# A change to a kernel

A Trainium2 kernel in raw Bass. Each change is traced through the code before it is run; then its result is given, and at the end why.

## The inputs

The reference program's inputs, by name, type and shape:

~~~text
x: float32 [2, 2048, 512]
ctx_1024: float32 [2, 77, 512]
L0_attn_Wz: float32 [4, 512, 128]
L0_attn_bz: float32 [4, 128]
L0_attn_Wh: float32 [4, 512, 128]
L0_attn_bh: float32 [4, 128]
L0_attn_Wg: float32 [512, 512]
L0_attn_bg: float32 [512]
L0_xattn_Wq: float32 [512, 512]
L0_xattn_bq: float32 [512]
L0_xattn_Wk: float32 [512, 512]
L0_xattn_bk: float32 [512]
L0_xattn_Wv: float32 [512, 512]
L0_xattn_bv: float32 [512]
L0_xattn_Wo: float32 [512, 512]
L0_xattn_bo: float32 [512]
L0_ffn_gate_W: float32 [512, 4]
L0_ffn_gate_b: float32 [4]
L0_ffn_W1: float32 [4, 512, 512]
L0_ffn_b1: float32 [4, 512]
L0_ffn_g1: float32 [4, 512]
L0_ffn_be1: float32 [4, 512]
L0_ffn_W2: float32 [4, 512, 512]
L0_ffn_b2: float32 [4, 512]
L0_ffn_g2: float32 [4, 512]
L0_ffn_be2: float32 [4, 512]
~~~

## The kernel

This version passes the check below. Parts that the changes do not touch are left out, as marked.

~~~python
from contextlib import ExitStack
import numpy as np
import concourse.bass as bass
from concourse import mybir
F32, F32R, I32 = mybir.dt.float32, mybir.dt.float32r, mybir.dt.int32
ACT = mybir.ActivationFunctionType
ALU = mybir.AluOpType
AX = mybir.AxisListType
P = 128
B, S, D = 2, 2048, 512
T = B * S
KC = D // P
CH = 512
TPC = CH // P
NCH = T // CH
NT = T // P
CPB = S // CH
NH, DH = 16, 32
HPG = P // DH
SK = 77
# ... lines 21 to 24 left out
NE = 4
EPS = 1e-5
MASKED = 2.0 ** 99
Q_SCALE = -float(DH) ** -0.5
NSLOT = 2 * T // P + NE - 1
REG = (T // P + NE + 2) * P
EARLY_CH = NCH - 4
EARLY = 2 * EARLY_CH * TPC - (NE - 1)
# ... lines 33 to 39 stand in the diff
ROW_BZ, ROW_BH, ROW_BG, ROW_BQ, ROW_BK, ROW_G1, ROW_BE1 = 0, 4, 8, 12, 16, 20, 36
NROWS = 52
TABW = NE * REG // P
def need(engine, semaphore, value):
    if isinstance(value, int) and value <= 0:
        return
    engine.wait_ge(semaphore, value)
def need_alone(engine, semaphore, value, passed):
    need(engine, semaphore, value)
    engine.sem_inc(passed, 1)
def decoder_layer(nc, io, out, scratch_kind="Internal"):
    ctx = ExitStack()
    with ctx:
        def sb(name, shape, dt):
            return ctx.enter_context(nc.sbuf_tensor(name, shape, dt))
        def sem(name):
            return ctx.enter_context(nc.semaphore(name))
        def sems(names):
            return [sem(n) for n in names.split()]
# ... lines 59 to 62 left out
        slots_d = dram("slot_table", [NE * REG, 2], I32)
# ... lines 64 to 70 left out
        R = sb("operands", [P, 136 * KB_], F32R)
        F = sb("rows", [P, 64 * KB_], F32)
        def r_at(kb, n):
            return R[:, int(kb * KB_):int(kb * KB_) + n]
        def f_at(kb, n):
            return F[:, int(kb * KB_):int(kb * KB_) + n]
# ... lines 77 to 87 left out
        ring = f_at(0, 3 * TPC * D).rearrange("p (r j f) -> p r j f", r=3, j=TPC)
# ... lines 89 to 100 left out
        tab0 = f_at(18, TABW * 2).bitcast(I32).rearrange("p (n w) -> p n w", w=2)
        x1T, qT, outT = (w_at(kb) for kb in (0, 32, 99.25))
        last_hi = r_at(24, KC * CH).rearrange("p (m t) -> p m t", m=KC)
        last_lo = [r_at(kb, 2 * CH).rearrange("p (m t) -> p m t", m=2) for kb in (131.25, 4)]
# ... lines 105 to 109 left out
        pb = [f_at(32 + 5 * i, TPC * GK).rearrange("p (j g) -> p j g", j=TPC) for i in range(2)]
        xf = f_at(50, TPC * D).rearrange("p (j f) -> p j f", j=TPC)
        base = f_at(58, 2 * D).rearrange("p (i f) -> p i f", i=2)
        xfT = f_at(42, TPC * KC * P).rearrange("p (j k t) -> p j k t", j=TPC, k=KC)
        bo_rows = f_at(62, D)
        weights = r_at(8, 4 * NE * KC * D).rearrange("p (e w a k f) -> p e w a k f", e=NE, w=2, a=2, k=KC)
        xT = r_at(0, 2 * KC * P).rearrange("p (a k t) -> p a k t", a=2, k=KC)
        hTc = r_at(4, 2 * KC * P).rearrange("p (a k t) -> p a k t", a=2, k=KC)
# ... lines 118 to 123 stand in the diff
        y2 = [f_at(kb, D) for kb in (42, 44)]
        ident = sb("ident", [P, P], F32)
        before = sb("before", [P, P], F32)
# ... lines 127 to 130 left out
        tok_i = sb("token_ints", [P, TPC], I32)
# ... lines 132 to 150 left out
        kth = sb("kth_of", [P, 2, TPC, NE], F32)
        counts = sb("counts", [P, TPC + 1, NE], F32)
# ... lines 153 to 158 stand in the diff
        plan_e = sb("plan_experts", [P, NSLOT + 3], I32)
        plan_row = sb("plan_rows", [P, NSLOT], I32)
        plan_around = sb("plan_arounds", [P, (NSLOT + 1) // 2], I32)
# ... lines 162 to 165 left out
        tile_int = sb("tile_ints", [P, PLANNED], I32)
        total = sb("expert_totals", [P, NE], F32)
        total_i = sb("expert_total_ints", [P, NE], I32)
        tiles = sb("expert_tiles", [P, NE], F32)
        taken = sb("expert_tiles_taken", [P, NE], F32)
        first = sb("expert_first_tile", [P, NE], F32)
        jump = sb("expert_row_jump", [P, NE], F32)
        gix = [sb(f"gather_rows{i}", [P, 1], I32) for i in range(2)]
# ... lines 174 to 200 left out
        (const_ready, prow_in, ptr_done, pcol_ready, ctx_in, wk_in, wv_in, wz_in, wh_in, wg_in, bv_in,
         w_hi, w_lo, ctxT_done, ctxT_hi, ctxT_lo, k_done, k_hi, k_lo, v_done, v_ready, v_hi, v_lo,
         zero_out, vb_out, kzero, pool_step, dve_passed, pool_passed) = sems(
# ... lines 204 to 206 left out
        (x_in, ln1_stat, ln1_aggr, ln1_eps, ln1_rstd, xn_ready, a_t_done, xnT_hi, a_t_read, z_done,
         h_done, z_ready, b_ready, a_ready, h_ready, carry_ready, hT_hi, hT_lo, g_done, gate_ready, gh_ready,
         x1_out, ln2_stat, ln2_aggr, ln2_eps, ln2_rstd, split_hi, split_lo, split_out) = sems(
# ... lines 210 to 212 left out
        (consts_done, tok_ready, gw_in, bo_in, x1_in, vb_in, mask_ready, x1n_ready, x1b_ready, b_t_done, x1T_hi, b_t_read,
         mm_done, mm_read, qT_hi, s_done, s_read, shift_ready, p_rec, p_ready, pT_hi, outT_hi,
         ln3_stat, ln3_aggr, ln3_eps, ln3_rstd, xf_ready, base_scaled, base_ready, route, route_exp,
         scattered, scattered_aside, prefill_ready, prefill_out) = sems(
# ... lines 217 to 219 left out
            "scattered scattered_aside prefill_ready prefill_out")
        (b1_in, b2_in, g2_in, be2_in, tail_gate_done, tail_gate_read, tail_pos_done, tail_pos_read, plan, plan_ready, experts_ready, cx_done, cx_hi, cx_lo, primed, m1_filled, m1_done,
         ch_done, relu_done, hh_ready, hl_ready, m2_filled, m2_done, c1_stat, c1_aggr, c2_stat, c2_aggr, c_eps, c_rstd,
         nm_ready, n1_ready, scale_ready, v2_ready, wb_ready, y2_ready) = sems(
            "b1_in b2_in g2_in be2_in tail_gate_done tail_gate_read tail_pos_done tail_pos_read plan plan_ready experts_ready cx_done cx_hi cx_lo primed m1_filled m1_done "
            "ch_done relu_done hh_ready hl_ready m2_filled m2_done c1_stat c1_aggr c2_stat c2_aggr c_eps c_rstd "
# ... lines 226 to 232 stand in the diff
        xf_out = [sem(f"xf_out{i}") for i in range(TPC)]
        base_out = [sem(f"base_out{i}") for i in range(2)]
        def t_group(c):
            return 0 if isinstance(c, int) and c == 0 else 8 * c - 4
        def tg_group(c):
            return 8 * (NCH - 1) + 4 if isinstance(c, int) and c == NCH - 1 else 8 * c + 8
# ... lines 239 to 265 left out
        def last_in_bank(order, c, name):
            before_c = c - 1 if isinstance(c, int) else 1 if len(groups_of(order, 1)) == len(order) else 2
            own = groups_of(order, c)
            at = index_in(order, c, name)
            older = [] if isinstance(c, int) and c < 0 else groups_of(order, before_c)
            row = older + own[:at]
            same = [i for i, (_, bank) in enumerate(row) if bank == own[at][1]]
# ... lines 273 to 277 left out
        def slot3(c):
            return ring[:, (c + NCH) % 3] if isinstance(c, int) else ring[:, bass.ds((c + NCH) % 3, 1)].rearrange(
                "p r j f -> p (r j) f")
        def out_part(c, a, m):
            if isinstance(c, int) and c == NCH - 1:
                return last_hi[:, m, :] if a == HI else last_lo[m // 2][:, m % 2, :]
            return outT[:, a, m, :]
        def expert_at(engine, i):
            return engine.value_load(plan_e[0:1, bass.ds(i, 1)], min_val=0, max_val=NE - 1)
# ... lines 287 to 299 stand in the diff
                    tile(n, u, around[u:u + 5], NSLOT)
            for i in range(NSLOT - 5, NSLOT):
                if i % 2 == 0:
                    around = experts_around(engine, i // 2)
                tile(i // 2, i % 2, around[i % 2:i % 2 + 5], NSLOT - 1 - i)
# ... lines 305 to 308 left out
        def _(sp):
            for name, row, n in (("L0_attn_bz", ROW_BZ, 4), ("L0_attn_bh", ROW_BH, 4)):
                sp.dma_start(prow[row:row + n, :], io[name]).then_inc(prow_in, 16)
            for name, row in (("L0_attn_bg", ROW_BG), ("L0_xattn_bq", ROW_BQ), ("L0_xattn_bk", ROW_BK)):
                sp.dma_start(prow[row:row + KC, :], io[name].rearrange("(k p) -> k p", p=P)).then_inc(prow_in, 16)
            for name, row in (("L0_ffn_g1", ROW_G1), ("L0_ffn_be1", ROW_BE1)):
# ... lines 315 to 331 left out
            sp.dma_start(xf_d[T:T + P, :], zeros_r[:, 0:D].bitcast(F32)).then_inc(zero_out, 16)
            sp.dma_start(out[T:T + P, :], zeros_r[:, 0:D].bitcast(F32)).then_inc(zero_out, 16)
# ... lines 334 to 347 left out
            sp.wait_ge(prefill_ready, 1)
            sp.dma_start(slots_d.rearrange("(p n) w -> p n w", p=P), tab0[:, :, :]).then_inc(prefill_out, 16)
# ... lines 350 to 397 left out
            late = EARLY_CH * CH
            sp.dma_start(xf_d[late:T, :], io["x"].rearrange("b s f -> (b s) f")[late:T, :]).then_inc(xf_filled, 16)
# ... lines 400 to 415 left out
            def store_base(c, j, rows=None):
                t = 4 * c + j
                need(sp, base_ready, t + 1)
                sp.dma_start(out_v[t] if isinstance(t, int) else out_v[bass.ds(t, 1)].rearrange("n p f -> p (n f)"),
                             base[:, j % 2] if rows is None else rows).then_inc(base_out[j % 2], 16)
# ... lines 421 to 433 left out
            sp.wait_ge(xf_filled, 16)
# ... lines 435 to 439 left out
            with sp.Fori(2, CPB) as c:
                b_chunk(c)
            b_chunk(CPB)
            with sp.Fori(CPB + 1, NCH - 2) as c:
# ... lines 444 to 450 left out
                sp.wait_ge(w_in[s], 16)
                sp.sem_inc(experts_ready, 1)
# ... lines 453 to 471 stand in the diff
            sp.wait_ge(b_t_done, t_num(last, f"p3{U - 1}") + 1)
            load_rows(b2_rows, "L0_ffn_b2", b2_in)
# ... lines 474 to 477 left out
            for i in range(2):
                sp.wait_ge(base_out[i], 16 * 2 * last)
# ... lines 480 to 490 left out
            for i in range(2):
# ... lines 492 to 502 stand in the diff
                last = None
# ... lines 504 to 698 left out
            def positions(c, at, name, totals=False):
                mm_free(at, name)
                pe.wait_ge(route, NROUTE * c + ROUTE_COUNTED)
# ... lines 702 to 817 left out
            def rows_in(n, u):
                i = 2 * n + u
                pe.wait_ge(gathered[u], 16 * (n + 1))
# ... lines 821 to 843 left out
            def c_tile(n, u, experts, after):
                i = 2 * n + u
                early = i if isinstance(i, int) else FRONT
# ... lines 847 to 849 left out
                if early == 0:
                    pe.wait_ge(b_t_read, t_num(tail, "xf3") + 1)
                    prime(m2_bank[0])
                    gate_products(tail_bank, tail, range(TPC)).then_inc(tail_gate_done, 1)
# ... lines 854 to 859 left out
                if early == 0:
                    pe.wait_ge(tail_gate_read, 1)
                    pe.wait_ge(route, NROUTE * last + ROUTE_COUNTED)
                    position_products(tail_bank, True).then_inc(tail_pos_done, 1)
            last, tail = NCH - 1, NCH
# ... lines 865 to 868 left out
            pe.wait_ge(plan_ready, 1)
# ... lines 870 to 872 left out
            pe.wait_ge(mm_read, mm_num(tail, "o3") + 1)
# ... lines 874 to 878 left out
            pe.wait_ge(mm_read, mm_num(tail, "r") + 1)
            tiles_of(pe, c_tile)
        @block.scalar
        def _(act):
# ... lines 883 to 893 left out
            for m in range(KC):
                act.wait_ge(k_done, m + 1)
                for hl in range(HPG):
                    rows = slice(hl * DH, (hl + 1) * DH)
                    nc.scalar.activation(kblk[rows, HI, :, m, hl * SK:(hl + 1) * SK],
                                         z_bank[m % 2][rows, 0:B * SK].rearrange("p (b s) -> p b s", b=B),
                                         ACT.Identity, bias=pcol[rows, ROW_BK + m:ROW_BK + m + 1]).then_inc(k_hi, 1)
# ... lines 901 to 983 left out
            def route_weights(c):
                act.wait_ge(route, NROUTE * c + ROUTE_SHIFTED)
# ... lines 986 to 1095 left out
            def hidden(i, e):
                act.wait_ge(ch_done, i + 1)
                for k in range(KC):
                    at = slice(k * P, (k + 1) * P)
                    nc.scalar.activation(ch_bank[:, at], ch_bank[:, at], ACT.Relu,
                                         scale=pcol[:, bass.ds(e * KC + (ROW_G1 + k), 1)],
                                         bias=pcol[:, bass.ds(e * KC + (ROW_BE1 + k), 1)]).then_inc(relu_done, 1)
                need(act, m2_done, i)
# ... lines 1104 to 1109 stand in the diff
            def hidden_norm(i, u):
                act.wait_ge(nm_ready, i + 1)
# ... lines 1112 to 1114 left out
            def c_tile(n, u, experts, after):
                i = 2 * n + u
                early = i if isinstance(i, int) else FRONT
                if after >= 2:
                    fill_first(i + 2, u, experts[4])
                if early < 2:
                    hidden(i, experts[2])
                    act.wait_ge(primed, 3 + early)
                fill_second(i, u, experts[2])
                if early >= 2:
                    hidden(i, experts[2])
                if early == 0:
                    act.wait_ge(b_t_done, t_num(NCH, "xf3") + 1)
                    for j in range(TPC):
                        act.wait_ge(xf_out[j], 16 * NCH)
                    act.dma_start(be2_rows, io["L0_ffn_be2"].rearrange("e f -> (e f)").partition_broadcast(P).rearrange(
# ... lines 1131 to 1137 stand in the diff
                if after >= 1:
                    hidden_norm(i + 1, 1 - u)
                if after >= 3:
                    rows_hi(i + 3, 1 - u)
                if 1 <= early < 3:
                    base_in_place(NCH - 1, early + 1)
# ... lines 1144 to 1146 left out
            act.wait_ge(plan_ready, 1)
# ... lines 1148 to 1162 left out
        def _(dve):
# ... lines 1164 to 1183 left out
            for m in range(KC):
                for hl in range(HPG):
                    dve.wait_ge(k_hi, HPG * m + hl + 1)
                    rows = slice(hl * DH, (hl + 1) * DH)
                    keys = slice(hl * SK, (hl + 1) * SK)
                    V.scalar_tensor_tensor(kblk[rows, LO, :, m, keys],
# ... lines 1190 to 1192 left out
                                           ALU.add, ALU.subtract).then_inc(k_lo, 1)
# ... lines 1194 to 1207 left out
            def ln1_apply(c):
                dve.wait_ge(ln1_rstd, c + 1)
                need(dve, a_t_done, t_group(c - 1) + 4 if not (isinstance(c, int) and c == 0) else 0)
                for j in range(TPC):
                    V.tensor_scalar(xn[:, j, :], xr(c, j), mv1[:, j, 0:1], rs1[:, j:j + 1],
                                    ALU.subtract, ALU.mult).then_inc(xn_ready, 1)
# ... lines 1214 to 1223 left out
            def recurrence(c, m):
# ... lines 1225 to 1228 left out
                V.scalar_tensor_tensor(zb[:, m % 2, :], h_bank[m % 2], pcol[:, ROW_BH + m:ROW_BH + m + 1],
                                       za[:, m % 2, :], ALU.add, ALU.mult).then_inc(b_ready, 1)
                dve.wait_ge(b_ready, n + 1)
                V.tensor_scalar(za[:, m % 2, :], za[:, m % 2, :], -1.0, 1.0, ALU.mult, ALU.add).then_inc(a_ready, 1)
                dve.wait_ge(a_ready, n + 1)
                need(dve, carry_ready, n - 3)
                V.tensor_tensor_scan(hT[:, m, :], za[:, m % 2, :], zb[:, m % 2, :], carry_at(c, m, 0),
                                     ALU.mult, ALU.add).then_inc(h_ready, 1)
# ... lines 1237 to 1241 left out
            def x1_rows(c, j):
                g = tg_group(c) + j
                dve.wait_ge(a_t_done, g + 1)
                V.tensor_tensor(xr(c, j), t_bank[j % 2], xr(c, j), ALU.add).then_inc(a_t_read, 1)
# ... lines 1246 to 1255 left out
            def gated(c, m):
                dve.wait_ge(gate_ready, 4 * c + m + 1)
                V.tensor_tensor(ghT[:, m, :], gate[:, m % 2, :], hT[:, m, :], ALU.mult).then_inc(gh_ready, 1)
            def a_chunk(c, first=False, ahead=2):
# ... lines 1260 to 1282 left out
                    if ahead >= 2 and m == 2:
                        ln1_stats(c + 2)
# ... lines 1285 to 1295 stand in the diff
                dve.wait_ge(v_done, b + 1)
                V.tensor_tensor(v_rows[0:SK, b, :], h_bank[b][0:SK, :], bv_rows[0:SK], ALU.add).then_inc(v_ready, 1)
# ... lines 1298 to 1312 left out
            V.scalar_tensor_tensor(wq[:, LO], raw[3], Q_SCALE, wq[:, HI].bitcast(F32), ALU.mult,
                                   ALU.subtract).then_inc(w_lo, 1)
# ... lines 1315 to 1323 left out
            def x1_rows_n(c):
# ... lines 1325 to 1328 left out
                for j in range(TPC):
                    t = 4 * c + j
                    V.tensor_scalar(x1n[:, j, :], slot3(c)[:, j, :], mean2[:, bass.ds(t, 1)], rs2[:, bass.ds(t, 1)],
                                    ALU.subtract, ALU.mult).then_inc(x1n_ready, 1)
# ... lines 1333 to 1336 left out
            def q_lo(c, m):
                dve.wait_ge(qT_hi, 4 * c + m + 1)
                V.scalar_tensor_tensor(qT[:, LO, m, :], mb(c - 1, f"q{m}"), pcol[:, ROW_BQ + m:ROW_BQ + m + 1],
                                       qT[:, HI, m, :].bitcast(F32), ALU.add, ALU.subtract).then_inc(mm_read, 1)
# ... lines 1341 to 1361 left out
            def x2_rows(c, at, j):
# ... lines 1363 to 1365 left out
                V.tensor_tensor(slot3(c)[:, j, :], mb(at, f"o{j}"), slot3(c)[:, j, :], ALU.add).then_inc(mm_read, 1)
# ... lines 1367 to 1375 left out
            def ln3_apply(c, at, j):
                dve.wait_ge(ln3_rstd, 2 * c + j // 2 + 1)
                if j % 2 == 0:
                    need(dve, base_ready, 4 * (c - 1) + j + 2)
                    V.tensor_scalar_add(base_scale[:, j:j + 2], rs3[:, j:j + 2], 1.0)
                    V.scalar_tensor_tensor(base_shift[:, j:j + 2], mv3[:, j:j + 2, 0], -1.0, rs3[:, j:j + 2], ALU.mult,
                                           ALU.mult).then_inc(base_scaled, 1)
# ... lines 1383 to 1385 left out
                V.tensor_scalar(xf[:, j, :], slot3(c)[:, j, :], mv3[:, j, 0:1], rs3[:, j:j + 1],
                                ALU.subtract, ALU.mult).then_inc(xf_ready, 1)
            def xf_features(c, at, j):
                dve.wait_ge(b_t_done, t_num(at, f"xf{j}") + 1)
                V.tensor_copy(xfT[:, j].rearrange("p k t -> p (k t)"), tb(at, f"xf{j}")).then_inc(b_t_read, 1)
# ... lines 1391 to 1403 left out
            def choose(c, at):
                step = Steps(c)
# ... lines 1406 to 1410 left out
                own = gs[:, :, :].unsqueeze(3).to_broadcast([P, TPC, NE, NE])
# ... lines 1412 to 1419 left out
            def count(c):
                step = Steps(c, ROUTE_CHOSEN)
# ... lines 1422 to 1436 left out
            def weigh(c):
                step = Steps(c, ROUTE_SHIFTED)
# ... lines 1439 to 1442 left out
                step(V.tensor_reduce(grec[:, 0, :], gexp[:, 1], AX.X, ALU.add))
                step(V.reciprocal(grec[:, 1, :], grec[:, 0, :]))
                step(V.tensor_tensor(gexp[:, 1], gexp[:, 1], grec[:, 1, :].unsqueeze(2).to_broadcast([P, TPC, NE]),
                                     ALU.mult))
                step(V.tensor_tensor(kth[:, :], is_k[:, :], gexp[:, 1].unsqueeze(1).to_broadcast([P, 2, TPC, NE]),
                                     ALU.mult))
                step(V.tensor_reduce(kval[:, 0], kth[:, :, :, :], AX.X, ALU.add))
                assert step.n == ROUTE_WEIGHED
            def slots(c, at, name="r", aside=0):
                step = Steps(c, ROUTE_WEIGHED)
                if at is None:
                    dve.wait_ge(tail_pos_read, 1)
                else:
                    dve.wait_ge(mm_read, mm_num(at, name) + 1)
                step(V.tensor_tensor(kth[:, :], is_k[:, :], pos[:, :, :].unsqueeze(1).to_broadcast([P, 2, TPC, NE]),
                                     ALU.mult))
                step(V.tensor_reduce(kval[:, 1], kth[:, :, :, :], AX.X, ALU.add))
                if not aside:
                    need(dve, scattered, 16 * 2 * TPC * min(c, NCH - 2) if isinstance(c, int) else 16 * 2 * TPC * c)
# ... lines 1462 to 1467 stand in the diff
            class Plan:
                n = 0
# ... lines 1470 to 1473 left out
            plan_step = Plan()
            def expert_tiles(add):
                plan_step(V.tensor_scalar(total_i[:, :], total[:, :], float(add), None, ALU.add))
                plan_step(V.tensor_scalar(total_i[:, :], total_i[:, :], P.bit_length() - 1, None, ALU.arith_shift_right))
                plan_step(V.tensor_copy(tiles[:, :], total_i[:, :]))
            def first_tiles():
                plan_step(V.memset(first[:, 0:1], 0.0))
                for e in range(1, NE):
# ... lines 1482 to 1496 stand in the diff
                    plan_step(V.tensor_scalar(tile_ge[:, e - 1, 0:count], number, first[:, e:e + 1], None, ALU.is_ge))
                    plan_step(V.scalar_tensor_tensor(rows, tile_ge[:, e - 1, 0:count], jump[:, e - 1:e], rows,
                                                     ALU.mult, ALU.add))
            def plan_experts(at, count):
                experts, rows = tile_e[:, 0:count], tile_row[:, 0:count]
                plan_step(V.tensor_tensor(experts, tile_ge[:, 0, 0:count], tile_ge[:, 1, 0:count], ALU.add))
                plan_step(V.tensor_tensor(experts, experts, tile_ge[:, 2, 0:count], ALU.add))
                plan_step(V.tensor_copy(plan_e[:, at:at + count], experts))
                plan_step(V.tensor_copy(plan_row[:, at:at + count], rows))
            def plan_early(part):
                if part == 0:
                    plan_step(V.tensor_copy(tile_no[:, :], tile_int[:, :]))
                    expert_tiles(0)
                    first_tiles()
                if part == 1:
                    plan_bases(EARLY, None)
                    plan_rows(EARLY)
                if part == 2:
                    plan_experts(0, EARLY)
                    plan_step(V.tensor_scalar(taken[:, :], first[:, :], -1.0, float(EARLY), ALU.mult, ALU.add))
                    plan_step(V.tensor_scalar(taken[:, :], taken[:, :], 0.0, None, ALU.max))
                    plan_step(V.tensor_tensor(taken[:, :], taken[:, :], tiles[:, :], ALU.min))
                    dve.sem_inc(plan_ready, 1)
# ... lines 1520 to 1531 left out
            def pack_plan(part):
# ... lines 1533 to 1540 left out
                if part == 1:
                    dve.sem_inc(plan_ready, 1)
            def b_turn(c, back=True, back2=True, totals=False, planned=False):
# ... lines 1544 to 1571 left out
                if back:
# ... lines 1573 to 1576 left out
                if back:
                    xf_features(c - 1, c, 0)
                max_scores(c, 3, 0)
                if back:
                    xf_features(c - 1, c, 1)
# ... lines 1582 to 1600 stand in the diff
                out_lo(c, 2)
                max_scores(c + 1, 0, 1)
# ... lines 1603 to 1613 stand in the diff
                if back:
                    choose(c - 1, c)
                out_lo(c, 3)
# ... lines 1617 to 1622 stand in the diff
                invert_sums(c, 1)
                x2_rows(c - 1, c, 1)
# ... lines 1625 to 1628 left out
                out_lo(c, 0)
                pT_lo_part(c, 1, (0, 1))
# ... lines 1631 to 1636 stand in the diff
                weigh(c - 2)
                out_lo(c, 1)
                max_scores(c, 3, 1)
                slots(c - 2, c)
                pT_lo_part(c, 2, (0, 1))
                invert_sums(c, 3)
                pT_lo_part(c, 2, (2,))
                x2_rows(c - 1, c, 3)
                xf_features(c - 1, c, 0)
                ln3_pair(c - 1, 1)
                xf_features(c - 1, c, 1)
# ... lines 1648 to 1651 left out
                pT_lo_part(c, 3, (2,))
                xf_features(c - 1, c, 2)
                rows_lo(0, 0)
                out_lo(c, 3)
                xf_features(c - 1, c, 3)
                gate_bias(c)
                choose(c - 1, c)
                count(c - 1)
            x1_rows_n(0)
            for j in range(TPC):
# ... lines 1662 to 1668 left out
            for m in range(KC):
                q_lo(0, m)
# ... lines 1671 to 1688 left out
            def statistics(i, which, src, ready, stat):
                need_alone(dve, ready, i + 1, dve_passed)
                V.bn_stats(c_st[:, which, :], src).then_inc(stat, 1)
            def moments(i, which, stat, aggr):
                need_alone(dve, stat, i + 1, dve_passed)
                V.bn_aggr(c_mv[:, which, :], c_st[:, which, :]).then_inc(aggr, 1)
            def add_eps(i, first, second):
                if first:
                    dve.wait_ge(c1_aggr, i + 2)
                if second:
# ... lines 1699 to 1707 stand in the diff
                                       ALU.mult).then_inc(nm_ready, 1)
            def hidden_lo(i):
# ... lines 1710 to 1712 left out
            def out_scale(n, u, e):
                i = 2 * n + u
                dve.wait_ge(c_rstd, i + 3)
                V.tensor_tensor(c_a[:, 0:1], c_rs[:, 1:2], tile_slots[:, bass.ds(i, 1), 1].bitcast(F32),
                                ALU.mult).then_inc(scale_ready, 1)
                V.scalar_tensor_tensor(v2, m2_bank[u], c_mv[:, 1, 0:1], row_of(g2_rows, e), ALU.subtract,
                                       ALU.mult).then_inc(v2_ready, 1)
            def out_rows(n, u):
# ... lines 1721 to 1723 left out
                V.tensor_copy(six[u][:, :], tile_slots[:, bass.ds(i, 1), 0]).then_inc(six_ready, 1)
                dve.wait_ge(v2_ready, i + 1)
                dve.wait_ge(wb_ready, i + 1)
                V.scalar_tensor_tensor(y2[u], v2, c_a[:, 0:1], wb_bank, ALU.mult, ALU.add).then_inc(y2_ready, 1)
            def c_tile(n, u, experts, after):
                i = 2 * n + u
                last = (n, 0) if u else (n - 1, 1)
                early = i if isinstance(i, int) else FRONT
                if early == 1:
                    dve.wait_ge(tail_pos_done, 1)
                    shifted_positions(tail_bank, True).then_inc(tail_pos_read, 1)
                if early >= 1:
                    statistics(i - 1, 1, m2_bank[1 - u], m2_done, c2_stat)
                    moments(i - 1, 1, c2_stat, c2_aggr)
# ... lines 1738 to 1744 stand in the diff
                    out_scale(*last, experts[1])
                hidden_lo(i)
                if early == 0:
# ... lines 1748 to 1751 left out
                if early >= 1:
# ... lines 1753 to 1756 left out
                if after >= 3:
                    rows_lo(i + 3, 1 - u)
                if early == 2:
                    weigh(NCH - 1)
                if early == 3:
                    slots(NCH - 1, None)
                if 4 <= early < 9:
                    plan_late(early - 4)
                if 9 <= early < 11:
                    pack_plan(early - 9)
            last, tail = NCH - 1, NCH
            last_turn(last)
            for j in range(2):
                x2_rows(last, tail, j)
            ln3_pair(last, 0)
            weigh(last - 1)
            x2_rows(last, tail, 2)
            for j in range(2):
                ln3_apply(last, tail, j)
# ... lines 1776 to 1781 stand in the diff
            rows_lo(1, 1)
            statistics(0, 0, m1_bank[0], m1_done, c1_stat)
            moments(0, 0, c1_stat, c1_aggr)
            add_eps(-1, True, False)
            for j in range(2):
                xf_features(last, tail, j)
            norm_shift(0)
            for j in range(2, TPC):
                xf_features(last, tail, j)
# ... lines 1791 to 1799 stand in the diff
            add_eps(i + 1, False, True)
            out_scale(i // 2, i % 2, expert_at(dve, i))
            out_rows(i // 2, i % 2)
        @block.gpsimd
        def _(pool):
            G = nc.gpsimd
            G.memset(half[:, :], -0.5)
            G.memset(causal[:, :], 0.0)
            G.memset(before[:, :], 1.0)
            G.memset(ones[:, :], 1.0)
            G.memset(tie[:, :, :], 0.0)
            for e in range(NE):
# ... lines 1812 to 1818 stand in the diff
                            pattern=[[-1, P]], channel_multiplier=1).then_inc(const_ready, 1)
            for e in range(1, NE):
                G.memset(tie[:, e, 0:e], 1.0)
            G.affine_select(out=causal[:, :], in_=causal[:, :], compare_op=ALU.is_ge, fill=MASKED, base=0,
                            pattern=[[-1, SK]], channel_multiplier=1)
            G.affine_select(out=before[:, :], in_=before[:, :], compare_op=ALU.is_gt, fill=0.0, base=0,
                            pattern=[[1, P]], channel_multiplier=-1).then_inc(consts_done, 1)
            def ln1_pow(c):
                pool.wait_ge(ln1_eps, c + 1)
                need(pool, xn_ready, 4 * c)
                G.tensor_tensor(rs1[:, :], ve1[:, :], half[:, 0:TPC], ALU.pow).then_inc(ln1_rstd, 1)
            def ln2_pow(c):
                t = bass.ds(4 * c, 4)
                pool.wait_ge(ln2_eps, c + 1)
                G.tensor_tensor(rs2[:, t], ve2[:, t], half[:, 0:TPC], ALU.pow).then_inc(ln2_rstd, 1)
# ... lines 1834 to 1841 left out
            def add_bo(c):
                for j in range(TPC):
                    need_alone(pool, x1n_ready, 4 * c + j + 1, pool_passed)
                    G.tensor_tensor(slot3(c)[:, j, :], slot3(c)[:, j, :], bo_rows, ALU.add).then_inc(x1b_ready, 1)
            def normalise(c, m):
                pool.wait_ge(p_rec, 4 * c + m + 1)
                p3 = pb[m % 2].rearrange("p j (h s) -> p (j h) s", h=HPG)
                G.tensor_tensor(p3, p3, srec[:, m % 2, :].unsqueeze(2).to_broadcast([P, TPC * HPG, SK]),
                                ALU.mult).then_inc(p_ready, 1)
            def ln3_pow(c, i):
                pool.wait_ge(ln3_eps, 2 * c + i + 1)
                need(pool, xf_ready, 4 * (c - 1) + 2 * i + 2)
                pair = slice(2 * i, 2 * i + 2)
                G.tensor_tensor(rs3[:, pair], ve3[:, pair], half[:, 0:2], ALU.pow).then_inc(ln3_rstd, 1)
            def scatter(c, j, aside=0, ks=range(2)):
                need_alone(pool, route, NROUTE * (c + 1), pool_passed)
                for k in ks:
                    G.indirect_dma_start(slots_d, bass.IndirectOffsetOnAxis(slot_ix[aside][:, k, j:j + 1], 0),
                                         payload[aside][:, j, k, :], None).then_inc(
                        scattered_aside if aside else scattered, 16)
            def b_turn(c, back=True, back3=True):
                normalise(c, 0)
                if back3:
                    scatter(c - 3, 0)
                    scatter(c - 3, 1)
                if back:
                    ln3_pow(c - 1, 0)
                normalise(c, 1)
                if back3:
                    scatter(c - 3, 2)
                    scatter(c - 3, 3)
                if back:
                    ln3_pow(c - 1, 1)
                normalise(c, 2)
                add_bo(c + 1)
                normalise(c, 3)
            def last_turn(c):
                normalise(c, 0)
                scatter(c - 3, 0)
                scatter(c - 3, 1)
                normalise(c, 1)
                ln3_pow(c - 1, 0)
                scatter(c - 3, 2)
# ... lines 1885 to 1903 stand in the diff
            add_bo(0)
            pool.wait_ge(prefill_out, 16)
            b_turn(0, back=False, back3=False)
            b_turn(1, back3=False)
            b_turn(2, back3=False)
            with pool.Fori(3, NCH - 1) as c:
# ... lines 1910 to 1913 left out
            def add_out(n, u):
# ... lines 1915 to 1917 left out
                need_alone(pool, six_ready, i + 1, pool_passed)
                G.indirect_dma_start(out, bass.IndirectOffsetOnAxis(six[u][:, 0:1], 0), y2[u], None,
                                     compute_op=ALU.add).then_inc(added[u], 16)
            def rstd(i, first, second):
# ... lines 1922 to 1925 left out
                G.tensor_tensor(c_rs[:, which], c_ve[:, which], half[:, which], ALU.pow).then_inc(c_rstd, 1)
            def c_tile(n, u, experts, after):
                i = 2 * n + u
                early = i if isinstance(i, int) else FRONT
# ... lines 1930 to 1936 stand in the diff
                    gather(n + 2 + u, 1 - u)
                if 1 <= early < 5:
                    scatter(last - 1, 2 + (early - 1) // 2, aside=1, ks=((early - 1) % 2,))
# ... lines 1940 to 1950 stand in the diff
            rstd(-1, True, False)
            for i in range(2):
                pool.wait_ge(base_out[i], 16 * EARLY_CH * TPC // 2)
            pool.wait_ge(zero_out, 160)
            tiles_of(pool, c_tile)
            add_out((NSLOT - 2) // 2, (NSLOT - 2) % 2)
            rstd(NSLOT, False, True)
            add_out((NSLOT - 1) // 2, (NSLOT - 1) % 2)
            pool.wait_ge(added[0], 16 * ((NSLOT + 1) // 2))
            pool.wait_ge(added[1], 16 * (NSLOT // 2))
# ... lines 1961 to 1971 left out
~~~

## The check

Each version is built for the chip and then run in the instruction-level simulator with its race detector on. The run must end, and the outputs must be finite and agree with the reference within bounds. A version can fail by a data race, a semaphore race, a deadlock, NaN or inf, wrong values, a read of memory that it has not written, or a refusal by the build. The simulator fills memory that was never written with NaN and refuses most reads of bytes that still belong to an earlier tile.

## Change 1, to the kernel above

~~~diff
--- before.py
+++ after.py
@@ -33,7 +33,7 @@
 PLANNED = max(EARLY, NSLOT - EARLY)
 FRONT = 18
 HI, LO = 0, 1
-ROUTE_CHOSEN, ROUTE_COUNTED, ROUTE_SHIFTED, ROUTE_WEIGHED, NROUTE = 6, 10, 12, 20, 27
+ROUTE_CHOSEN, ROUTE_COUNTED, ROUTE_SHIFTED, ROUTE_WEIGHED, NROUTE = 6, 10, 12, 20, 30
 V_PIECES = [(hl, u, max(u * UK - hl * SK, 0), min((u + 1) * UK, (hl + 1) * SK) - max(u * UK, hl * SK))
             for hl in range(HPG) for u in range(U) if max(u * UK, hl * SK) < min((u + 1) * UK, (hl + 1) * SK)]
 TERMS = ((HI, HI), (HI, LO), (LO, HI))
@@ -118,6 +118,7 @@
         b1_rows, b2_rows, g2_rows, be2_rows = (f_at(kb, NE * D).rearrange("p (e f) -> p e f", e=NE)
                                                for kb in (8, 32, 16, 50))
         tile_slots = f_at(24, 2 * NSLOT).bitcast(I32).rearrange("p (i w) -> p i w", w=2)
+        tables = [f_at(kb, 2 * TABW).bitcast(I32).rearrange("p (n w) -> p n w", w=2) for kb in (58, 24.75)]
         xg = [f_at(kb, D) for kb in (26, 28)]
         n1 = [f_at(kb, D) for kb in (30, 62)]
         v2 = f_at(40, D)
@@ -153,6 +154,8 @@
         pos = sb("positions", [P, TPC, NE], F32)
         kval = sb("kth_value", [P, 2, 2, TPC], F32)
         slot_ix = [sb(f"slot_rows{i}", [P, 2, TPC], I32) for i in range(2)]
+        slot_low = sb("slot_lows", [P, 2, TPC], I32)
+        slot_col = sb("slot_columns", [P, 2, TPC], I32)
         payload = [sb(f"slot_payload{i}", [P, TPC, 2, 2], I32) for i in range(2)]
         base_scale = sb("base_scale", [P, TPC], F32)
         base_shift = sb("base_shift", [P, TPC], F32)
@@ -226,7 +229,7 @@
             "nm_ready n1_ready scale_ready v2_ready wb_ready y2_ready")
         w_in = [sem(f"w_in{i}") for i in range(2 * NE)]
         slots_in = sem("slots_in")
-        first_gix, gix_ready, six_ready, xf_filled = sems("first_gix gix_ready six_ready xf_filled")
+        gix_ready, six_ready, xf_filled = sems("gix_ready six_ready xf_filled")
         gathered = [sem(f"gathered{i}") for i in range(2)]
         added = [sem(f"added{i}") for i in range(2)]
         split_in = [sem(f"split_in{i}") for i in range(2)]
@@ -287,13 +290,14 @@
         def experts_around(engine, n):
             packed = engine.value_load(plan_around[0:1, bass.ds(n, 1)], min_val=0, max_val=NE ** 6 - 1)
             return [packed % NE] + [packed // NE ** k % NE for k in range(1, 5)] + [packed // NE ** 5]
-        def tiles_of(engine, tile):
+        def tiles_of(engine, tile, late=None):
             around = [None] * 2 + [expert_at(engine, t) for t in range(2)]
             for i in range(FRONT):
                 around = around[-4:] + [expert_at(engine, i + 2)]
                 tile(i // 2, i % 2, around, NSLOT - 1 - i)
             engine.wait_ge(plan_ready, 2)
-            engine.wait_ge(slots_in, 16 * NSLOT)
+            if late is not None:
+                engine.wait_ge(*late)
             with engine.Fori(FRONT // 2, (NSLOT - 5) // 2) as n:
                 around = experts_around(engine, n)
                 for u in range(2):
@@ -453,19 +457,17 @@
             def load_rows(dst, name, loaded):
                 sp.dma_start(dst, io[name].rearrange("e f -> (e f)").partition_broadcast(P).rearrange(
                     "p (e f) -> p e f", e=NE)).then_inc(loaded, 16)
-            def load_slots(i):
-                row = sp.value_load(plan_row[0:1, bass.ds(i, 1)], min_val=0, max_val=NE * REG - P)
-                sp.dma_start(tile_slots[:, bass.ds(i, 1), :].rearrange("p i w -> p (i w)"),
-                             slots_d[bass.ds(row, P), :]).then_inc(slots_in, 16)
+            def load_table(n):
+                sp.dma_start(tables[n], slots_d.rearrange("(p n) w -> p n w", p=P)).then_inc(slots_in, 16)
             last = NCH - 1
             sp.wait_ge(split_out, 16 * 4 * NCH)
             sp.wait_ge(mm_done, mm_num(last - 1, "q3") + 1)
             load_expert(0)
             load_rows(b1_rows, "L0_ffn_b1", b1_in)
-            sp.wait_ge(plan_ready, 1)
             sp.wait_ge(scattered, 16 * 2 * TPC * EARLY_CH)
-            with sp.Fori(0, EARLY) as i:
-                load_slots(i)
+            for i in range(2):
+                sp.wait_ge(base_out[i], 16 * 2 * (last - 1))
+            load_table(0)
             for j in range(2):
                 store_xf(last - 1, j)
             expert_in(0)
@@ -492,11 +494,9 @@
                 sp.wait_ge(base_out[i], 16 * 2 * NCH)
             for j in range(TPC):
                 sp.wait_ge(xf_out[j], 16 * NCH)
-            sp.wait_ge(plan_ready, 2)
             sp.wait_ge(scattered, 16 * 2 * (NT - TPC))
             sp.wait_ge(scattered_aside, 16 * 2 * TPC)
-            with sp.Fori(EARLY, NSLOT) as i:
-                load_slots(i)
+            load_table(1)
         @block.tensor
         def _(pe):
             def product(dst, terms, n_k, stationary, moving):
@@ -1104,6 +1104,7 @@
                 act.wait_ge(relu_done, KC * (i + 1))
                 hi_part(hTc[:, HI].rearrange("p k t -> p (k t)"), ch_bank).then_inc(hh_ready, 1)
             def weighed_be2(n, u, e):
+                act.wait_ge(gix_ready, 2 * n + u + 1)
                 need(act, y2_ready, 2 * n + u)
                 nc.scalar.activation(wb_bank, row_of(be2_rows, e), ACT.Copy,
                                      scale=tile_slots[:, bass.ds(2 * n + u, 1), 1].bitcast(F32)).then_inc(wb_ready, 1)
@@ -1131,7 +1132,6 @@
                         "p (e f) -> p e f", e=NE)).then_inc(be2_in, 16)
                 if early == 1:
                     route_weights(NCH - 1)
-                    act.wait_ge(slots_in, 16 * EARLY)
                     act.wait_ge(be2_in, 16)
                 if early >= 1:
                     weighed_be2(*((n, 0) if u else (n - 1, 1)), experts[1])
@@ -1285,11 +1285,9 @@
                 if ahead >= 2:
                     ln1_apply(c + 2)
             dve.wait_ge(consts_done, 1)
-            V.memset(tab0[:, :, 1], 0)
+            V.memset(tab0[:, :, 1], 0).then_inc(prefill_ready, 1)
             V.tensor_copy(tok[:, :], tok_i[:, :]).then_inc(tok_ready, 1)
             V.memset(counts[:, 0, :], 0.0)
-            V.tensor_scalar(tab0[:, :, 0], tab0[:, :, 0], P - 1, T, ALU.bitwise_and,
-                            ALU.bitwise_or).then_inc(prefill_ready, 1)
             ln1_stats(0)
             dve.wait_ge(bv_in, 16)
             for b in range(B):
@@ -1462,6 +1460,11 @@
                 step(V.tensor_copy(payload[aside][:, :, :, 0], tok[:, :].unsqueeze(2).to_broadcast([P, TPC, 2])))
                 step(V.tensor_copy(payload[aside][:, :, :, 1].bitcast(F32), kval[:, 0].rearrange("p k j -> p j k")))
                 step(V.tensor_copy(slot_ix[aside][:, :, :], kval[:, 1, :, :]))
+                step(V.tensor_scalar(slot_low[:, :, :], slot_ix[aside][:, :, :], P - 1, None, ALU.bitwise_and))
+                step(V.tensor_scalar(slot_col[:, :, :], slot_ix[aside][:, :, :], P.bit_length() - 1, None,
+                                     ALU.arith_shift_right))
+                step(V.scalar_tensor_tensor(slot_ix[aside][:, :, :], slot_low[:, :, :], float(TABW),
+                                            slot_col[:, :, :], ALU.mult, ALU.add))
                 step(V.tensor_copy(counts[:, 0, :], counts[:, TPC, :]))
                 step(V.tensor_scalar_add(tok[:, :], tok[:, :], float(CH)))
                 assert step.n == NROUTE
@@ -1482,15 +1485,13 @@
                     plan_step(V.tensor_tensor(first[:, e:e + 1], first[:, e - 1:e], tiles[:, e - 1:e], ALU.add))
             def plan_bases(count, skipped):
                 number, rows = tile_no[:, 0:count], tile_row[:, 0:count]
-                plan_step(V.tensor_scalar(jump[:, :], tiles[:, :], -float(P), float(REG), ALU.mult, ALU.add))
-                plan_step(V.tensor_scalar(rows, number, float(P), None, ALU.mult))
-                if skipped is not None:
-                    plan_step(V.scalar_tensor_tensor(jump[:, 0:NE - 1], skipped[:, 1:NE], float(P), jump[:, 0:NE - 1],
-                                                     ALU.mult, ALU.add))
-                    plan_step(V.scalar_tensor_tensor(jump[:, 0:NE - 1], skipped[:, 0:NE - 1], -float(P),
-                                                     jump[:, 0:NE - 1], ALU.mult, ALU.add))
-                    plan_step(V.tensor_scalar(total[:, 0:1], skipped[:, 0:1], float(P), None, ALU.mult))
-                    plan_step(V.tensor_scalar(rows, rows, total[:, 0:1], None, ALU.add))
+                plan_step(V.tensor_scalar(jump[:, :], tiles[:, :], -1.0, float(REG // P), ALU.mult, ALU.add))
+                if skipped is None:
+                    plan_step(V.tensor_copy(rows, number))
+                else:
+                    plan_step(V.tensor_tensor(jump[:, 0:NE - 1], jump[:, 0:NE - 1], skipped[:, 1:NE], ALU.add))
+                    plan_step(V.tensor_tensor(jump[:, 0:NE - 1], jump[:, 0:NE - 1], skipped[:, 0:NE - 1], ALU.subtract))
+                    plan_step(V.tensor_scalar(rows, number, skipped[:, 0:1], None, ALU.add))
             def plan_rows(count):
                 number, rows = tile_no[:, 0:count], tile_row[:, 0:count]
                 for e in range(1, NE):
@@ -1582,19 +1583,17 @@
                 q_lo(c + 1, 0)
                 out_lo(c, 1)
                 max_scores(c, 3, 1)
-                if planned:
-                    plan_early(0)
                 pT_lo_part(c, 2, (0, 1))
                 q_lo(c + 1, 1)
                 pT_lo_part(c, 2, (2,))
                 if back:
                     xf_features(c - 1, c, 2)
                 invert_sums(c, 3)
+                q_lo(c + 1, 2)
+                if back:
+                    xf_features(c - 1, c, 3)
                 if planned:
-                    plan_early(1)
-                q_lo(c + 1, 2)
-                if back:
-                    xf_features(c - 1, c, 3)
+                    plan_early(0)
                 if back2:
                     weigh(c - 2)
                 max_scores(c + 1, 0, 0)
@@ -1603,11 +1602,11 @@
                 pT_lo_part(c, 3, (0, 1))
                 if back2:
                     slots(c - 2, c)
+                if planned:
+                    plan_early(1)
                 q_lo(c + 1, 3)
                 pT_lo_part(c, 3, (2,))
                 invert_sums(c + 1, 0)
-                if planned:
-                    plan_early(2)
                 if back:
                     gate_bias(c)
                 max_scores(c + 1, 1, 0)
@@ -1617,6 +1616,7 @@
             def last_turn(c):
                 pT_lo_part(c, 0, (0, 1))
                 max_scores(c, 1, 1)
+                plan_early(2)
                 x2_rows(c - 1, c, 0)
                 pT_lo_part(c, 0, (2,))
                 count(c - 2)
@@ -1631,6 +1631,9 @@
                 ln3_apply(c - 1, c, 0)
                 ln3_apply(c - 1, c, 1)
                 pT_lo_part(c, 1, (2,))
+                dve.wait_ge(slots_in, 16)
+                for u in range(2):
+                    gather_rows(u, u, tables[0])
                 x2_rows(c - 1, c, 2)
                 max_scores(c, 3, 0)
                 invert_sums(c, 2)
@@ -1699,9 +1702,11 @@
                     dve.wait_ge(c2_aggr, i)
                 which = slice(0 if first else 1, 2 if second else 1)
                 V.tensor_scalar_add(c_ve[:, which], c_mv[:, which, 1], EPS).then_inc(c_eps, 1)
-            def gather_rows(n, u):
-                need(dve, gathered[u], 16 * n)
-                V.tensor_copy(gix[u][:, :], tile_slots[:, bass.ds(2 * n + u, 1), 0]).then_inc(gix_ready, 1)
+            def gather_rows(i, u, table):
+                column = dve.value_load(plan_row[0:1, bass.ds(i, 1)], min_val=0, max_val=TABW - 1)
+                need(dve, gathered[u], 16 * (i // 2))
+                V.tensor_copy(tile_slots[:, bass.ds(i, 1), :], table[:, bass.ds(column, 1), :])
+                V.tensor_copy(gix[u][:, :], table[:, bass.ds(column, 1), 0]).then_inc(gix_ready, 1)
             def norm_shift(i):
                 dve.wait_ge(c_rstd, i + 1)
                 V.scalar_tensor_tensor(c_nm[:, 0:1], c_mv[:, 0, 0:1], -1.0, c_rs[:, 0:1], ALU.mult,
@@ -1738,7 +1743,7 @@
                 if early >= 1 or after >= 1:
                     add_eps(i, after >= 1, early >= 1)
                 if after >= 5:
-                    gather_rows(n + 2 + u, 1 - u)
+                    gather_rows(i + 5, 1 - u, tables[early >= FRONT])
                 if after >= 1:
                     norm_shift(i + 1)
                 if early >= 1:
@@ -1776,6 +1781,8 @@
             x2_rows(last, tail, 3)
             ln3_pair(last, 1)
             read_positions(tail)
+            for u in range(2):
+                gather_rows(2 + u, u, tables[0])
             slots(last - 1, tail, aside=1)
             for j in range(2, TPC):
                 ln3_apply(last, tail, j)
@@ -1791,9 +1798,9 @@
             statistics(1, 0, m1_bank[1], m1_done, c1_stat)
             moments(1, 0, c1_stat, c1_aggr)
             rows_lo(2, 0)
+            gather_rows(4, 0, tables[0])
             dve.wait_ge(g2_in, 16)
-            dve.wait_ge(slots_in, 16 * EARLY)
-            tiles_of(dve, c_tile)
+            tiles_of(dve, c_tile, (slots_in, 32))
             i = NSLOT - 1
             statistics(i, 1, m2_bank[i % 2], m2_done, c2_stat)
             moments(i, 1, c2_stat, c2_aggr)
@@ -1812,7 +1819,7 @@
                 G.memset(region0[:, e:e + 1], float(e * REG))
             G.iota(tok_i[:, :], pattern=[[P, TPC]], base=0, channel_multiplier=1)
             G.iota(tile_int[:, :], pattern=[[1, PLANNED]], base=0, channel_multiplier=0)
-            G.iota(tab0[:, :, 0], pattern=[[1, TABW]], base=0, channel_multiplier=TABW)
+            G.iota(tab0[:, :, 0], pattern=[[0, TABW]], base=T, channel_multiplier=1)
             G.memset(ident[:, :], 0.0).then_inc(pool_step, 1)
             pool.wait_ge(pool_step, 1)
             G.affine_select(out=ident[:, :], in_=ident[:, :], compare_op=ALU.not_equal, fill=1.0, base=0,
@@ -1885,19 +1892,14 @@
                 scatter(c - 3, 3)
                 normalise(c, 2)
                 for u in range(2):
-                    gather(0, u, own=True)
+                    gather(0, u)
                 normalise(c, 3)
                 ln3_pow(c - 1, 1)
-            def gather(n, u, own=False):
+            def gather(n, u):
                 i = 2 * n + u
                 need(pool, cx_done, i - 1)
                 need(pool, gathered[u], 16 * n)
-                if own:
-                    need_alone(pool, slots_in, 16 * EARLY, pool_passed)
-                    G.tensor_copy(gix[u][:, :], tile_slots[:, bass.ds(i, 1), 0]).then_inc(first_gix, 1)
-                    need_alone(pool, first_gix, i + 1, pool_passed)
-                else:
-                    need_alone(pool, gix_ready, i + 1 - 5, pool_passed)
+                need_alone(pool, gix_ready, i + 1, pool_passed)
                 G.indirect_dma_start(xg[u], None, xf_d, bass.IndirectOffsetOnAxis(gix[u][:, 0:1], 0)).then_inc(
                     gathered[u], 16)
             pool.wait_ge(bo_in, 16)
@@ -1930,7 +1932,7 @@
                 if early >= 1 or after >= 1:
                     rstd(i, after >= 1, early >= 1)
                 if early == 0:
-                    gather(2, 0, own=True)
+                    gather(2, 0)
                 if early >= 2:
                     add_out(n - 1, u)
                 if after >= 5:
@@ -1940,11 +1942,11 @@
                 if 5 <= early < 13:
                     scatter(last, (early - 5) // 2, ks=((early - 5) % 2,))
             last = NCH - 1
-            gather(1, 0, own=True)
+            gather(1, 0)
             for j in range(TPC):
                 scatter(last - 2, j)
             ln3_pow(last, 0)
-            gather(1, 1, own=True)
+            gather(1, 1)
             ln3_pow(last, 1)
             for j in range(2):
                 scatter(last - 1, j, aside=1)
~~~

### Trace

**Step 1. The hunks in order.**
- NROUTE goes 27 to 30.
- `tables` are two views of `F` at 58 KB and 24.75 KB. `slot_low` and `slot_col` are new SBUF tensors. `first_gix` goes.
- `tiles_of` takes an optional `late` wait in place of `slots_in, 16 * NSLOT`.
- SP: the per-tile `load_slots` becomes two whole-table `load_table(n)`, each adding 16 to `slots_in`. Its `plan_ready` waits go and a `base_out` wait is added.
- ACT: `weighed_be2` waits `gix_ready`, and `slots_in, 16 * EARLY` goes.
- DVE: the prefill shrinks to a memset. `slots` gains three steps. `plan_bases` counts columns. `plan_early` parts move later. `gather_rows` reads a table by `plan_row`, fills `tile_slots` and `gix`, and is called in `last_turn`, in the tail and in `c_tile`.
- Pool: the iota becomes T+p. `gather` loses `own` and always waits `gix_ready >= i + 1`.

**Step 2. Constants.** T=4096, NCH=8, NSLOT=67, REG=4864, TABW=152, EARLY=29, FRONT=18. Row r of `slots_d` loads to partition r//152, column r%152. Slot s goes to row (s&127)*152 + (s>>7), so column s>>7 holds one tile, partition s&127. The largest value, 19455, is exact in fp32. `slots` had 7 steps after 20; three more give 30, so the assert holds.

**Step 3. Plan columns.** `jump` = 38 - tiles and `rows` = number: the old formulas divided by 128. With `skipped`, the sums `skipped[1:] - skipped[:-1]` and `number + skipped[0]` match too. Trailing tiles sit in expert 3's region: 114 + 32 + 2 = 148, under the bound of 151.

**Step 4. Prefill.** `iota` with pattern `[[0, TABW]]`, base T, multiplier 1 writes T+p. The memset fills the other word after `consts_done`, which a later Pool instruction raises. Empty slots of one tile point at 128 different spare rows.

**Step 5. Space of the tables.** A table is 1216 bytes. `tables[1]` spans 24.75 to 25.94 KB; `tile_slots` is 536 bytes from 24 KB and `xg[0]` starts at 26, so they are disjoint. `tables[0]` lies in `base[:, 0]`. SP waits `base_out[i] >= 16 * 2 * 6`, which covers chunks 0 to 5. Whether chunk 6 still uses `base` is decided by left-out lines; `store_base(..., rows)` and `base_in_place` allow another place.

**Step 6. `tile_slots`.** Could ACT read before the write? The copy into it precedes the `gix` copy on DVE, whose queue the Trainium skill (PSUM page) calls strict FIFO, and ACT waits `gix_ready` for that tile. DVE's own read in `out_scale` comes later, behind `c_rstd`, which follows a `c_eps` that DVE raised after the copy. No gap appears here.

**Step 7. `slots_in`.** Could the second load help meet the first wait of 16? `load_table(1)` waits `scattered_aside`, which needs `slots(last - 1, ..., aside=1)`, later on DVE than `dve.wait_ge(slots_in, 16)`. The loads do not overlap in that way.

**Step 8. The whole-table read against scatters.** `load_table(0)` waits `scattered >= 16 * 2 * 4 * 4 = 512`, chunks 0 to 3. Pool's `last_turn(7)` then issues `scatter(4, 0)` after `normalise(7, 0)`, with a wait on `route` only. The old loads read only full early tiles; the new one reads all 19456 rows, including those that chunk 4 writes. No printed wait orders the two. The values used are unharmed, since columns of full early tiles are already written. It is a possible data race, if the detector resolves indirect addresses.

**Step 9. Gather order, first trips.** `gix_ready` increments on DVE: `last_turn` runs `gather_rows(0, 0)` and `gather_rows(1, 1)`, giving 2. Pool's `gather(0, u)` in `last_turn` waits for 1 and 2: met, once `slots_in` has reached 16. SP's waits for that load concern scatters of turn 6 and base stores of chunk 5, not DVE's later work as far as printed lines show.

**Step 10. The tail on Pool.** The order is `gather(1, 0)`, `scatter(last - 2, j)`, `ln3_pow(last, 0)`, `gather(1, 1)`, `ln3_pow(last, 1)`. `gather(1, 0)` has i = 2, so `need_alone(pool, gix_ready, i + 1, pool_passed)` waits for 3. Before the change this gather used `own=True` and Pool copied the rows itself, so it needed nothing new from DVE.

**Step 11. The tail on DVE.** Who makes the third `gix_ready`? `gather_rows(2 + u, u, tables[0])`, after `read_positions(tail)`. In front of it stands:
`for j in range(2): ln3_apply(last, tail, j)`.
For j=0 that runs `dve.wait_ge(ln3_rstd, 2 * c + j // 2 + 1)`, with c=7 a wait for 15.

**Step 12. Count of `ln3_rstd`.** Each `ln3_pow` adds 1. Chunks 0 to 6 give 14: the turns give `ln3_pow(c - 1, 0)` and `(c - 1, 1)`, and `last_turn(7)` gives chunk 6's pair. The fifteenth is `ln3_pow(last, 0)`, which stands behind `gather(1, 0)` in Pool's stream. So Pool holds at `gix_ready >= 3` with the value 2, and DVE holds at `ln3_rstd >= 15` with the value 14. Neither line can run first on any schedule: both waits block their in-order streams.

**Step 13. Could another increment break the cycle?** `gix_ready` is raised only in `gather_rows`; its next calls, for tiles 4 and up, are later still. The pow needs `ln3_eps` of chunk 7, which DVE's `ln3_pair(last, 0)` supplies before the block, but Pool never reaches it. The cycle stands.

**Step 14. Remaining places.** `gather_rows(i + 5, 1 - u, ...)` waits `gathered` at (i+5)//2 = n+2+u, as before. `tables[early >= FRONT]` picks table 1 from i=18 on, after `slots_in` 32. The DVE value loads of `plan_row` follow `plan_early(2)`; the body of `Plan` is left out.

**Step 15. Weighing.** The circular wait of steps 10 to 13 is certain on every schedule. The overlap of step 8 depends on timing and on how indirect writes are tracked. The forecast is that Pool and DVE stop on each other in the tail of the attention phase, so the kernel never ends.

Verdict before the run: it deadlocks (chance of passing: 4 in 100).

### Result

The version failed with a data race.

~~~text
RaceCondition: Single-core race (core 0)
WRITE(slot_table) without proper synchronization with prior op READ(slot_table) that updates slots_in to 16, but this WRITE only waited on slots_in >= 0. Both are SDMA packets (numbered per (queue, engine) ring, over the whole run, in the order their producers registered them): prior is packets on HWDGE queue of SP (qSPDynamicHW) engines 0,1,2,3,4,5,6,7,8,9,10,11,12,13,14,15 (#201 on engine 0); current is packet #32 on SWDGE queue 0 (qPoolDynamic) engine 0: different DMA queues, and nothing but a waited semaphore orders packets across queues. Remedy: wait the earlier DMA's semaphore before iss [cut]
Prior Instruction I-477 :  SP DMACopy wait:S[base_out1]>=192 out=[dt.int32@rows_set+14848:[[16384, 128], [1, 304]]] in=[dt.int32@slot_table_set:[[304, 128], [1, 304]]] queue=qSPDynamicHW mode=Copy oob_is_err=True cce_op=AluOpType.bypass single_packet=False ant_dge_precooked=True  update:S[slots_in]+=16
Current Instruction I-16369 :  PL DMACopy out=[dt.int32@slot_table_set:[[2, 19456], [1, 2]]] in=[dt.int32@slot_payload0_set:[[16, 128], [1, 2]], dt.int32@slot_rows0_set:[[8, 128], [1, 1]], R[Pool_last_index_16367]] queue=qPoolDynamic mode=Copy oob_is_err=True cce_op=AluOpType.bypass single_packet=False ant_dge_precooked=False  update:S[scattered]+=16
~~~

## Trying a fix

Step 8 found this race: `load_table(0)` is I-477, which raises `slots_in` to 16, and I-16369 is a Pool scatter into `slot_table` that waited only for 0. The repair needs that count before `scatter(c - 3, 0)`. Steps 10 to 12 hold, so `gather_rows(2 + u, ...)` must also precede `ln3_apply(last, tail, 0)`.

~~~diff
--- before.py
+++ after.py
@@ -1777,4 +1777,6 @@
             weigh(last - 1)
             x2_rows(last, tail, 2)
+            for u in range(2):
+                gather_rows(2 + u, u, tables[0])
             for j in range(2):
                 ln3_apply(last, tail, j)
@@ -1782,6 +1784,4 @@
             ln3_pair(last, 1)
             read_positions(tail)
-            for u in range(2):
-                gather_rows(2 + u, u, tables[0])
             slots(last - 1, tail, aside=1)
             for j in range(2, TPC):
@@ -1885,4 +1885,5 @@
             def last_turn(c):
                 normalise(c, 0)
+                pool.wait_ge(slots_in, 16)
                 scatter(c - 3, 0)
                 scatter(c - 3, 1)
~~~

The wait puts every scatter from chunk 4 on behind the first table read; the SP waits before that read concern only chunks already scattered or stored. The moved copies need `gathered` at 16, which Pool's `last_turn` supplies, so `gix_ready` reaches 4 before DVE asks for `ln3_rstd` 15. The second increment of `slots_in` stays ordered after the new wait. Left-out users of `base` and of 24.75 KB remain the risk; passing is somewhat more likely than not. Chance of passing: 64 in 100.

The patched version passed the check.

The run confirms that the three edits together pass; none was tested alone, and the patched version was not run on a chip. The patch cures the race, giving up any overlap of the table read with `normalise(c, 1)`. "concern only chunks already scattered or stored" is false: SP also waits for `split_out` and `mm_done`, which step 9 leaves out as well. "must also precede" is too strong: moving `gather(1, 0)` behind `ln3_pow(last, 0)` also breaks the circle.

## Why change 1 failed

By the Trainium skill's DMA page the ordering a kernel author has between DMAs is the completion semaphore, and in change 1 nothing orders chunk 4's scatters behind that of `load_table(0)`. The earlier `load_slots` read 128 rows of one full early tile, which chunk 4 does not write; that disjointness likely protected it.

On a chip the overlap itself looks harmless: four chunks give at least 29 full tiles, table 0 is used only for those columns, and table 1 is loaded later. That is arithmetic from the code, not run.

The trace in hindsight. Step 8 found the pair that failed. Step 15 then ranked it under the deadlock as something that "depends on timing and on how indirect writes are tracked". That was assumed, and so was step 8's condition "if the detector resolves indirect addresses". With no wait in either direction, the pair is unordered on every schedule, and the read covers all 19456 rows, so it overlaps chunk 4's writes however indirect addresses are tracked. Pool also reaches these scatters in `last_turn`, before the `gather(1, 0)` of steps 10 to 13, so the race is met first.

The deadlock count holds when recomputed: 14 increments of `ln3_rstd` before `gather(1, 0)`, a DVE wait for 15, and `gix_ready` at 2 against 3. No run shows it, because the race stopped the first run. It would hang a chip too. The patched version does not have it: both calls `gather_rows(2 + u, u, tables[0])` now stand in front of `ln3_apply(last, tail, 0)`.

To carry over. When a DMA that read one tile's rows becomes a read of the whole table, list every scatter into that table, issued before the read or still to come, and find the semaphore wait that orders each with the read. Rank an unordered pair by where its instructions stand in the stream, ahead of a deadlock that lies later.
